# A change to a kernel

A Trainium2 kernel in Tile for eight cores. Each change is traced through the code before it is run; then its result is given, and at the end why.

## The inputs

From the reference program:

~~~python
kernel_name = 'mk_seq_preln_d1_jaxref_r4_bf00db'
~~~

The reference program's inputs, by name, type and shape, before any split over the cores:

~~~text
L0_attn_x: bfloat16 [1, 4096, 256]
L0_attn_rms_w: bfloat16 [256]
L0_attn_W_in: bfloat16 [256, 1024]
L0_attn_conv_w: bfloat16 [512, 1, 4]
L0_attn_conv_b: bfloat16 [512]
L0_attn_W_x: bfloat16 [512, 544]
L0_attn_W_dt: bfloat16 [512, 512]
L0_attn_A_log: bfloat16 [512, 16]
L0_attn_W_out: bfloat16 [512, 256]
L0_ffn_w1: bfloat16 [8, 256, 704]
L0_ffn_w3: bfloat16 [8, 256, 704]
L0_ffn_w2: bfloat16 [8, 704, 256]
~~~

## The kernel

This version passes the check below.

~~~python
import numpy as np
from contextlib import ExitStack
import concourse.tile as tile
from concourse import mybir, bass
from concourse.masks import make_identity
ALU = mybir.AluOpType
AF = mybir.ActivationFunctionType
BF = mybir.dt.bfloat16
F32 = mybir.dt.float32
G8 = [list(range(8))]
EPS = 1e-5
T = 512
H = 256
NS = 8
NCH = 8
def input_shard_spec():
    return {"L0_attn_A_log": (("core_a", "core_b"), "hbm"), "L0_attn_W_dt": (None, ("core_a", "core_b"))}
def kernel(tc, ins, outs):
    nc = tc.nc
    x_d = ins["L0_attn_x"]
    out = outs[0]
    tri = np.zeros((8, 8), np.float32)
    for r in range(8):
        tri[r, :r] = 1.0
    tri_d = nc.inline_tensor(tri, name="tri")
    with ExitStack() as st:
        const = st.enter_context(tc.tile_pool(name="const", bufs=1))
        work = st.enter_context(tc.tile_pool(name="work", bufs=2))
        dram = st.enter_context(tc.tile_pool(name="dram", bufs=1, space=bass.MemoryType.DRAM))
        ps_ = st.enter_context(tc.tile_pool(name="psum", bufs=1, space=bass.MemoryType.PSUM))
        big = st.enter_context(tc.tile_pool(name="big", bufs=2))
        sm = st.enter_context(tc.tile_pool(name="sm", bufs=2))
        def psum(tag, dtype=F32, shape=(128, T)):
            return ps_.tile(list(shape), dtype, name="ps_" + tag, tag=tag, bufs=2 if tag in ("A", "bx") else 1)
        fa = [big.tile([128, 2816], BF, name=f"fa{i}", tag="w13", bufs=4) for i in range(3)]
        fb = [big.tile([128, 1536], BF, name=f"fb{i}", tag="w2", bufs=4) for i in range(3)]
        xb = big.tile([128, 2048], BF, name="xb", tag="wT")
        gb = [big.tile([128, 2048], BF, name=f"gb{i}", tag="G") for i in range(2)]
        dts = big.tile([128, 8, T], BF, name="dts", tag="ae", bufs=3)
        uTs = big.tile([128, 8, T], BF, name="uTs", tag="ae", bufs=3)
        Mxt = big.tile([128, 8, T], BF, name="Mxt", tag="ae", bufs=3)
        def carve(buf, off, shape):
            v = buf[:, off:off + int(np.prod(shape))]
            pat = {1: "p a -> p a", 2: "p (a b) -> p a b", 3: "p (a b c) -> p a b c"}[len(shape)]
            return v.rearrange(pat, **dict(zip("abc"[:len(shape)], shape)))
        pid = nc.sync.partition_id()
        x_sb = carve(xb, 0, (4, 256))
        nc.sync.dma_start(out=x_sb.rearrange("i (pb par) d -> i pb (par d)", pb=2),
                          in_=x_d[0, bass.ds(pid * T, T), :].rearrange("(pb i par) d -> i pb (par d)", pb=2, par=2))
        xh_sb = carve(xb, 1024, (256,))
        nc.vector.memset(xh_sb, 0.0)
        nc.sync.dma_start(out=xh_sb[0:3, :], in_=x_d[0, bass.ds((pid + 7) % 8 * T + (T - 3), 3), :])
        def load(eng, t, src):
            eng.dma_start(out=t, in_=src)
            return t
        kp = "(k p) c -> p k c"
        wx = carve(fa[0], 0, (4, 544))
        wx_d = ins["L0_attn_W_x"][:, :].rearrange(kp, p=128)
        load(nc.scalar, wx[:, 0:2], wx_d[:, 0:2])
        alog = load(nc.scalar, const.tile([128, NS], BF, name="alog")[:], ins["L0_attn_A_log"][:, :])
        cw = load(nc.scalar, const.tile([128, 4, 4], BF, name="cw")[:], ins["L0_attn_conv_w"][:, :, :].rearrange("(b p) o k -> p b (o k)", p=128))
        load(nc.scalar, wx[:, 2:4], wx_d[:, 2:4])
        msk = const.tile([128, 8], F32, name="msk")
        nc.sync.dma_start(out=msk[:], in_=tri_d[bass.ds(pid, 1), :].rearrange("a b -> (a b)").partition_broadcast(128))
        rmsw = load(nc.sync, const.tile([128, 2], BF, name="rmsw")[:], ins["L0_attn_rms_w"][:].rearrange("(k p) -> p k", p=128))
        wdt = load(nc.sync, carve(fa[0], 2176, (4, 128)), ins["L0_attn_W_dt"][:, :].rearrange(kp, p=128))
        win = load(nc.sync, carve(fa[1], 0, (2, 1024)), ins["L0_attn_W_in"][:, :].rearrange(kp, p=128))
        cb = load(nc.sync, const.tile([128, 4], BF, name="cb")[:], ins["L0_attn_conv_b"][:].rearrange("(b p) -> p b", p=128))
        xF = const.tile([128, 4, 256], BF, name="xF")
        xv = x_d[0].rearrange("(m kk r t) d -> kk r t m d", m=4, kk=2, r=8)
        for kk in range(2):
            nc.sync.dma_start(out=xF[kk * 64:(kk + 1) * 64], in_=xv[kk, bass.ds(pid, 1)].rearrange("a t m d -> (a t) m d"))
        wo = load(nc.sync, const.tile([128, 4, 256], BF, name="wo")[:], ins["L0_attn_W_out"][:, :].rearrange(kp, p=128))
        ident = const.tile([128, 128], BF, name="ident")
        make_identity(nc, ident[:])
        def diag(o, src, n):
            nc.gpsimd.affine_select(o, src.unsqueeze(2).to_broadcast([128, n, 128]), [[0, n], [1, 128]],
                                    ALU.is_equal, 0.0, base=0, channel_multiplier=-1)
        ord_ = st.enter_context(ExitStack())
        ET = mybir.EngineType
        ord_.enter_context(tc.manual_schedule(engines={ET.Activation, ET.DVE, ET.PE, ET.Pool, ET.SP}))
        half = const.tile([128, 4], F32, name="half")
        nc.vector.memset(half[:], -0.5)
        zero = const.tile([128, T], BF, name="zero")
        nc.vector.memset(zero[:], 0.0)
        def keep_warm(n, tag="m"):
            ps = psum(tag)
            for _ in range(n):
                nc.tensor.matmul(ps[:], zero[:, 0:128], zero[:], start=True, stop=True)
        keep_warm(8)
        warm = const.tile([128, 1], F32, name="warm")
        nc.scalar.activation(warm[:], half[:, 0:1], AF.Exp)
        negA = const.tile([128, NS], F32, name="negA")
        nc.scalar.activation(negA[:], alog, AF.Exp)
        nc.scalar.activation(warm[:], half[:, 0:1], AF.Silu)
        def moments(mv, srcs):
            for b, src in enumerate(srcs):
                stt = work.tile([128, 6], F32, name="stt", tag="stt")
                nc.vector.bn_stats(stt[:], src)
                nc.vector.bn_aggr(mv[:, b, :], stt[:])
        def norm_scale(sc, var):
            nc.vector.tensor_scalar(sc, var, 1.0 + EPS, EPS * EPS, ALU.mult, ALU.add)
            nc.gpsimd.tensor_tensor(sc, sc, half[:, 0:sc.shape[1]], ALU.pow)
        wxT = carve(fa[2], 0, (4, T))
        Mxs = carve(fa[1], 2048, (4, 128))
        Mx = Mxt[:]
        for i in range(4):
            tp = psum("A" if i % 2 else "bx", BF)
            for k in range(4):
                nc.tensor.transpose(tp[:, k * 128:(k + 1) * 128], wx[:, k, i * 128:(i + 1) * 128], ident[:])
            nc.scalar.copy(wxT[:, i, :], tp[:])
        ps = psum("g", F32, (128, 4, 128))
        for k in range(4):
            for i in range(4):
                nc.tensor.matmul(ps[:, k, :], wxT[:, i, k * 128:(k + 1) * 128], wdt[:, i, :], start=(i == 0), stop=(i == 3))
        nc.scalar.copy(Mxs, ps[:])
        keep_warm(6, "o")
        Mxv = Mx.rearrange("p r (k c) -> p r k c", k=4)
        srcs = [x_sb[:, b, :] for b in range(4)] + [xh_sb]
        mv = const.tile([128, 5, 2], F32, name="mv")
        sc = const.tile([128, 5], F32, name="sc")
        moments(mv[:, 0:2], srcs[0:2])
        norm_scale(sc[:, 0:2], mv[:, 0:2, 1])
        moments(mv[:, 2:4], srcs[2:4])
        norm_scale(sc[:, 2:4], mv[:, 2:4, 1])
        moments(mv[:, 4:5], srcs[4:5])
        norm_scale(sc[:, 4:5], mv[:, 4:5, 1])
        xn = carve(fb[0], 0, (5, 256))
        def xnorm(b):
            nc.vector.tensor_scalar(xn[:, b, :], srcs[b], mv[:, b, 0:1], sc[:, b:b + 1], ALU.subtract, ALU.mult)
        xnorm(0)
        xnorm(1)
        with tc.collective(replica_groups=G8, shared_outs=[Mx], sems=1) as cc:
            inc = cc.remote_dma_broadcast_einops(Mx, Mxs.rearrange("p k c -> p (k c)"), remote_sem=cc.sems[0], repeat="R p f -> S p R f")
            cc.wait_inc(cc.sems[0], inc, acquire=[Mx])
        xnorm(2)
        xnorm(3)
        nc.vector.tensor_tensor(sc[:, 4:5], sc[:, 4:5], msk[:, 0:1], ALU.mult)
        xnorm(4)
        rwf = const.tile([128, 2], F32, name="rwf")
        nc.vector.tensor_copy(rwf[:], rmsw)
        cwf = const.tile([128, 4, 4], F32, name="cwf")
        nc.vector.tensor_copy(cwf[:], cw)
        cbf = const.tile([128, 4], F32, name="cbf")
        nc.vector.tensor_copy(cbf[:], cb)
        nc.vector.tensor_scalar(negA[:], negA[:], -1.0, None, ALU.mult)
        dcw = carve(fb[2], 0, (12, 128))
        diag(dcw, cw[:, 0:3].rearrange("p b k -> p (b k)"), 12)
        mvF = const.tile([128, 4, 2], F32, name="mvF")
        scF = const.tile([128, 4], F32, name="scF")
        rsF = const.tile([128, 4], F32, name="rsF")
        diagA = const.tile([128, NS, 128], BF, name="diagA")
        diag(diagA[:], negA[:], NS)
        moments(mvF[:, 0:2], [xF[:, m, :] for m in range(2)])
        xnT = carve(fb[1], 0, (2, 3 + T))
        xsp = carve(fa[2], 0, (4, 3 + T))
        xsT = const.tile([128, 4, 2, H], BF, name="xsT")
        for k in range(2):
            tp = psum("m" if k else "y", BF, (128, T + 128))
            for b in range(5):
                nc.tensor.transpose(tp[:, b * 128:(b + 1) * 128], xn[:, b, k * 128:(k + 1) * 128], ident[:])
            o = xnT[:, k, 3:3 + T].rearrange("p (pb i par) -> p pb par i", pb=2, par=2)
            i = tp[:, 0:T].rearrange("p (pb par i) -> p pb par i", pb=2, par=2)
            if k:
                nc.scalar.mul(o, i, rwf[:, k:k + 1])
                nc.scalar.mul(xnT[:, k, 0:3], tp[:, T:T + 3], rwf[:, k:k + 1])
            else:
                nc.vector.tensor_scalar(o, i, rwf[:, k:k + 1], None, ALU.mult)
                nc.vector.tensor_scalar(xnT[:, k, 0:3], tp[:, T:T + 3], rwf[:, k:k + 1], None, ALU.mult)
        keep_warm(4, "o")
        ph = psum("m", F32, (128, 4, 4))
        for c in range(4):
            for k in range(2):
                nc.tensor.matmul(ph[:, c, 0:3], win[:, k, c * 128:(c + 1) * 128], xnT[:, k, 0:3], start=(k == 0), stop=(k == 1))
        nc.vector.tensor_copy(xsp[:, :, 0:3], ph[:, :, 0:3])
        moments(mvF[:, 2:3], [xF[:, 2, :]])
        norm_scale(scF[:, 0:3], mvF[:, 0:3, 1])
        for c in (3, 0, 1, 2):
            ps = psum("bx" if c % 2 else "A")
            for k in range(2):
                nc.tensor.matmul(ps[:], win[:, k, c * 128:(c + 1) * 128], xnT[:, k, 3:3 + T], start=(k == 0), stop=(k == 1))
            if c == 3:
                nc.vector.tensor_copy(xsp[:, c, 3:3 + T], ps[:])
            else:
                nc.scalar.copy(xsp[:, c, 3:3 + T], ps[:])
        xnF = carve(gb[0], 0, (4, 256))
        xnFT = carve(gb[1], 0, (2, T))
        xln = const.tile([128, 4, 256], BF, name="xln")
        cv = carve(gb[0], 1024, (2, T))
        nc.vector.tensor_scalar(cv[:, 0, :], xsp[:, 3, 0:T], cwf[:, 3, 0:1], None, ALU.mult)
        for k in range(1, 4):
            nc.vector.tensor_scalar(cv[:, 1, :], xsp[:, 3, k:k + T], cwf[:, 3, k:k + 1], None, ALU.mult)
            nc.vector.tensor_tensor(cv[:, 0, :], cv[:, 0, :], cv[:, 1, :], ALU.add)
        moments(mvF[:, 3:4], [xF[:, 3, :]])
        norm_scale(scF[:, 3:4], mvF[:, 3:4, 1])
        nc.vector.tensor_scalar(rsF[:], mvF[:, :, 1], EPS, None, ALU.add)
        nc.gpsimd.tensor_tensor(rsF[:], rsF[:], half[:, 0:4], ALU.pow)
        for m in range(4):
            nc.vector.tensor_scalar(xnF[:, m, :], xF[:, m, :], mvF[:, m, 0:1], scF[:, m:m + 1], ALU.subtract, ALU.mult)
        def act_silu(c, src):
            nc.scalar.activation(xsT[:, c], src.rearrange("q (p two) -> q two p", two=2), AF.Silu, bias=cbf[:, c:c + 1])
        for c in range(3):
            ps = psum("A" if c % 2 else "bx")
            for k in range(4):
                nc.tensor.matmul(ps[:], dcw[:, c * 4 + k, :], xsp[:, c, k:k + T], start=(k == 0), stop=(k == 3))
            act_silu(c, ps[:])
            if c == 1:
                act_silu(3, cv[:, 0, :])
        def gate_t(k):
            tp = psum("o" if k else "g", BF)
            for m in range(4):
                nc.tensor.transpose(tp[:, m * 128:(m + 1) * 128], xnF[:, m, k * 128:(k + 1) * 128], ident[:])
            nc.vector.tensor_scalar(xnFT[:, k, :], tp[:], rwf[:, k:k + 1], None, ALU.mult)
        for k in range(2):
            gate_t(k)
        BCs = const.tile([128, 8, 64], BF, name="BCs")
        BCr = const.tile([128, 8, 64], BF, name="BCr")
        dtr = const.tile([128, 8, 2, 3, 128], BF, name="dtr")
        uTr = const.tile([128, 8, 4, 128], BF, name="uTr")
        psb = psum("m", F32, (128, 4, 32))
        for b in range(4):
            for k in range(4):
                nc.tensor.matmul(psb[:, b, :], xsT[:, k, b % 2, b // 2 * 128:(b // 2 + 1) * 128], wx[:, k, 512:544], start=(k == 0), stop=(k == 3))
        for j in range(2):
            nc.vector.tensor_copy(BCs[:, j, :].rearrange("p (bc b n) -> p bc b n", bc=2, b=4),
                                  psb[:].rearrange("p b (bc j n) -> p j bc b n", bc=2, j=2)[:, j])
        nc.vector.tensor_copy(BCs[:, 2:8, :].rearrange("p (c j) f -> p c (j f)", c=3),
                              BCs[:, 0:2, :].rearrange("p j f -> p (j f)").unsqueeze(1).to_broadcast([128, 3, 128]))
        dts_, uTs_ = (t[:].rearrange("p d f -> p (d f)").rearrange("p (pb d f) -> p pb d f", pb=2, d=8) for t in (dts, uTs))
        us = {}
        def both(t, pb, cc):
            return [t[:, pb, 4 * cc + j:4 * cc + j + 3:2, :] for j in range(2)]
        def dt(pb, cc):
            ps = psum("A" if cc else "bx", F32, (128, 2, H))
            for i in range(2):
                for k in range(4):
                    nc.tensor.matmul(ps[:, i, :], Mxv[:, 4 * cc + 2 * i, k, :], xsT[:, k, :, pb * 128:(pb + 1) * 128], start=(k == 0), stop=(k == 3))
            nc.scalar.activation(both(dts_, pb, cc)[0], ps[:], AF.Softplus)
        def dt_dup(pb, cc):
            a, b = both(dts_, pb, cc)
            nc.vector.tensor_copy(b, a)
        def u_mul(pb, cc):
            u = us[pb, cc] = carve(gb[1], 1024 + cc * T, (2, 2, 128)) if pb else work.tile([128, 2, 2, 128], BF, name="u", tag="u")[:]
            nc.vector.tensor_tensor(u, both(dts_, pb, cc)[0].rearrange("p i (a h) -> p i a h", a=2),
                                    xsT[:, 2 * cc:2 * cc + 2, :, pb * 128:(pb + 1) * 128], ALU.mult)
        def u_t(pb, cc):
            tp = psum("ymgo"[2 * pb + cc], BF, (128, 2, H))
            for i in range(2):
                for par in range(2):
                    nc.tensor.transpose(tp[:, i, par * 128:(par + 1) * 128], us[pb, cc][:, i, par, :], ident[:])
            a, b = both(uTs_, pb, cc)
            nc.vector.tensor_copy(a, tp[:])
            nc.vector.tensor_copy(b, a)
        resT = const.tile([128, 4, T], BF, name="resT")
        gps = {}
        def gate(c):
            ps = psum(("bx", "bx", "y", "m")[c])
            for k in range(2):
                nc.tensor.matmul(ps[:], win[:, k, 512 + c * 128:512 + (c + 1) * 128], xnFT[:, k, :], start=(k == 0), stop=(k == 1))
            th = work.tile([128, T], F32, name="thg", tag="thg", bufs=4)
            nc.scalar.activation(th[:], ps[:], AF.Tanh, scale=0.5)
            gps[c] = ps, th
        def gate_mul(c):
            ps, th = gps[c]
            nc.vector.scalar_tensor_tensor(resT[:, c, :], th[:], 1.0, ps[:], ALU.add, ALU.mult)
        a2a = "R P S F -> S P R F"
        def exchange(o, i):
            with tc.collective(replica_groups=G8, shared_outs=[o], sems=1) as cc:
                inc = cc.remote_dma_broadcast_einops(o, i, remote_sem=cc.sems[0], rearrange=a2a)
                cc.wait_inc(cc.sems[0], inc, acquire=[o])
        Ct = const.tile([128, 2, 128], BF, name="Ct")
        ct = const.tile([128, 2, 128], BF, name="ct")
        BB = const.tile([128, 8, 34], BF, name="BB")
        cbe = const.tile([128, 8, 2, NS], F32, name="cbe")
        cbs = const.tile([128, 8, 2], F32, name="cbs")
        def blocks(o, par):
            return BCr[:, :, o:o + 32].rearrange("p s (pb par n) -> p s pb par n", pb=2, par=2)[:, :, :, par, :]
        dBs = {}
        def diag_b(s, part):
            if part == 0:
                dBs[s] = big.tile([128, 34, 128], BF, name="dB", tag="dB")
            a, b = ((0, 16), (16, 34))[part]
            diag(dBs[s][:, a:b], BB[:, s, a:b], b - a)
        exchange(BCr[:], BCs[:])
        nc.vector.tensor_scalar(wo, wo, 0.5, None, ALU.mult)
        dt(0, 0)
        dt(0, 1)
        ins_ = [v for pb in range(2) for v in (dtr[:, :, pb, 0:2, :].rearrange("p s a h -> p s (a h)"),
                                               uTr[:, :, 2 * pb:2 * pb + 2, :].rearrange("p s b d -> p s (b d)"))]
        with tc.collective(replica_groups=G8, shared_outs=ins_, sems=4) as cc:
            incs = {}
            def send(i, src):
                incs[i] = cc.remote_dma_broadcast_einops(ins_[i], src, remote_sem=cc.sems[i], rearrange=a2a)
            dt_dup(0, 0)
            u_mul(0, 0)
            dt_dup(0, 1)
            send(0, dts_[:, 0])
            u_mul(0, 1)
            dt(1, 0)
            u_t(0, 0)
            u_t(0, 1)
            dt(1, 1)
            send(1, uTs_[:, 0])
            nc.vector.tensor_copy(Ct[:].rearrange("p pb (s r) -> p pb s r", s=8),
                                  BCr[:, :, 32:64].rearrange("p s (pb r) -> p pb s r", pb=2))
            nc.vector.tensor_copy(BB[:, :, 0:16].rearrange("p s (pb n) -> p s pb n", pb=2), blocks(0, 1))
            nc.vector.tensor_copy(BB[:, :, 16:32].rearrange("p s (pb n) -> p s pb n", pb=2), blocks(0, 0))
            nc.vector.tensor_tensor(cbe[:], blocks(0, 0), blocks(32, 0), ALU.mult)
            tp = psum("A", BF, (128, 2, 128))
            for pb in range(2):
                nc.tensor.transpose(tp[:, pb, :], Ct[:, pb, :], ident[:])
            dt_dup(1, 0)
            dt_dup(1, 1)
            send(2, dts_[:, 1])
            diag_b(0, 0)
            gate(0)
            u_mul(1, 0)
            u_mul(1, 1)
            nc.vector.tensor_copy(ct[:], tp[:])
            scr = dram.tile([128, H], BF, name="scr")
            nc.sync.dma_start(out=scr[:], in_=ct[:].rearrange("p a b -> p (a b)"))
            u_t(1, 0)
            u_t(1, 1)
            for c in range(1, 4):
                gate(c)
            send(3, uTs_[:, 1])
            nc.vector.reduce_sum(cbs[:], cbe[:], axis=mybir.AxisListType.X)
            nc.vector.tensor_copy(BB[:, :, 32:34], cbs[:])
            diag_b(0, 1)
            for i in range(4):
                cc.wait_inc(cc.sems[i], incs[i], acquire=[ins_[i]])
        cbcs, wTs, aes, Gs, bxs, hs, hps, ys_, ysns, yrs, w13_, w2_ = ({} for _ in range(12))
        def load_c(s):
            t = cbcs[s] = big.tile([128, 2, NS, H], BF, name="cbc", tag="cbc")
            for par in range(2):
                nc.sync.dma_start(out=t[:, par].rearrange("p n t -> p (n t)"),
                                  in_=scr[s * 16 + par * 8:s * 16 + par * 8 + 8, :].rearrange("a t -> (a t)").partition_broadcast(128))
        load_c(0)
        load_c(1)
        def later_ln(m):
            nc.gpsimd.tensor_scalar(xln[:, m, :], xF[:, m, :], mvF[:, m, 0:1], rsF[:, m:m + 1], ALU.subtract, ALU.mult)
        def pair_dt(s):
            e, o, eo = (dtr[:, s, :, a, :].rearrange("p s pb h -> p (s pb) h") for a in range(3))
            nc.vector.tensor_tensor(eo, e, o, ALU.add)
            nc.vector.memset(dtr[:, s, 0, 2, 0:1], 1e30)
        def odd_decay(s, g):
            if g == 0:
                wTs[s] = big.tile([128, 2, NS, 128], BF, name="wT", tag="wT")
            sl = slice(4 * g, 4 * g + 4)
            for pb in range(2):
                ps = psum("A")
                nc.tensor.matmul(ps[:], dtr[:, s, pb, 1, :], diagA[:, sl, :].rearrange("p a b -> p (a b)"), start=True, stop=True)
                nc.scalar.activation(wTs[s][:, pb, sl, :].rearrange("p a b -> p (a b)"), ps[:], AF.Exp)
        def odd_times_u(s, g):
            t = wTs[s][:, :, 4 * g:4 * g + 4, :]
            nc.vector.tensor_tensor(t, t, uTr[:, s, 0:4:2, :].unsqueeze(2).to_broadcast([128, 2, 4, 128]), ALU.mult)
        def decays(s, g, between=None):
            if g == 0:
                aes[s] = big.tile([128, 2, NS, H], BF, name="ae", tag="ae", bufs=3)
                Gs[s] = big.tile([128, NS, H], BF, name="G", tag="G")
            for n in range(4 * g, 4 * g + 4):
                if between and n % 4 in between:
                    between[n % 4]()
                nc.scalar.activation(aes[s][:, :, n, :].rearrange("p a (pb h) -> p pb a h", pb=2), dtr[:, s, :, 0:3:2, :], AF.Exp, scale=negA[:, n:n + 1])
            sl = slice(4 * g, 4 * g + 4)
            nc.gpsimd.tensor_tensor(Gs[s][:, sl, :], aes[s][:, 0, sl, :], cbcs[s][:, 0, sl, :], ALU.mult)
        def bx(s, g):
            n0 = 2 * g
            t = bxs[s, g] = psum("bx", F32, (128, 2, H))
            for pb in range(2):
                nc.tensor.matmul(t[:, :, pb * 128:(pb + 1) * 128], uTr[:, s, pb * 2 + 1, :], dBs[s][:, pb * 8 + n0:pb * 8 + n0 + 2, :], start=(pb == 0), stop=False, skip_group_check=True)
            for pb in range(2):
                for j in range(2):
                    nc.tensor.matmul(t[:, j, pb * 128:(pb + 1) * 128], wTs[s][:, pb, n0 + j, :], dBs[s][:, 16 + pb * 8 + n0 + j, :], start=False, stop=(s == 0 and pb == 1 and j == 1), skip_group_check=True)
            if s:
                nc.tensor.matmul(t[:, :, 0], ident[:], a0h[s][:, n0:n0 + 2], start=False, stop=True, skip_group_check=True)
        a0h, ghs = {}, {}
        a0 = const.tile([128, NCH, NS], F32, name="a0")
        dt0 = const.tile([128, NCH], F32, name="dt0")
        def first_decays():
            nc.vector.tensor_tensor(dt0[:], dtr[:, :, 0, 0, 0], dtr[:, :, 0, 1, 0], ALU.add)
            nc.vector.tensor_tensor(a0[:], dt0[:].unsqueeze(2).to_broadcast([128, NCH, NS]), negA[:].unsqueeze(1).to_broadcast([128, NCH, NS]), ALU.mult)
        def carry(s, gg):
            sl = slice(4 * gg, 4 * gg + 4)
            if gg == 0:
                a0h[s] = work.tile([128, NS], BF, name="a0h", tag="a0h")
            nc.vector.tensor_tensor(a0h[s][:, sl], a0[:, s, sl], hs[s - 1, gg][:, :, H - 1], ALU.mult)
        def scans(s, g):
            gg, n0 = g // 2, 2 * g
            if g % 2 == 0:
                hs[s, gg] = sm.tile([128, 4, H], BF, name="h", tag=f"h{gg}")
            h = hs[s, gg]
            k = g % 2 * 2
            return nc.vector.tensor_tensor_scan(h[:, k:k + 2, :].rearrange("p n t -> p (n t)"), aes[s][:, 1, n0:n0 + 2, :].rearrange("p n t -> p (n t)"),
                                         bxs[s, g][:].rearrange("p n t -> p (n t)"), 0.0, ALU.mult, ALU.add)
        def first_gh(s, gg):
            gh = ghs[s, gg] = sm.tile([128, 4, H], BF, name="gh", tag="gh")
            sl = slice(4 * gg, 4 * gg + 4)
            if s:
                nc.gpsimd.tensor_tensor(gh[:, :, 0], hs[s - 1, gg][:, :, H - 1], Gs[s][:, sl, 0], ALU.mult)
            else:
                nc.gpsimd.memset(gh[:, :, 0:1], 0.0)
        def times_c(s, gg, j0=0, j1=4):
            if j0 == 0:
                hps[s, gg] = sm.tile([128, 4, H], BF, name="hc", tag="hc"), ghs[s, gg]
            sl, j = slice(4 * gg + j0, 4 * gg + j1), slice(j0, j1)
            h, (hc, gh) = hs[s, gg], hps[s, gg]
            nc.vector.tensor_tensor(hc[:, j], h[:, j], cbcs[s][:, 1, sl, :], ALU.mult)
            nc.vector.tensor_tensor(gh[:, j, 1:H], h[:, j, 0:H - 1], Gs[s][:, sl, 1:H], ALU.mult)
        def y_acc(s, gg, j0=0, j1=4):
            if gg == 0 and j0 == 0:
                y = ys_[s] = psum("y", F32, (128, 2, H))
                for pb in range(2):
                    nc.tensor.matmul(y[:, 0, pb * 128:(pb + 1) * 128], uTr[:, s, pb * 2, :], dBs[s][:, 32 + pb, :], start=(pb == 0), stop=False, skip_group_check=True)
            y = ys_[s]
            hc, gh = hps[s, gg]
            for par, o in ((1, hc), (0, gh)):
                for j in range(j0, j1):
                    nc.tensor.matmul(y[:, par, :], ident[:], o[:, j, :], start=False, stop=(gg == 1 and j == 3), skip_group_check=True)
        def y_send(s, before=None):
            ysn = sm.tile([128, 8, 32, 2], BF, name="ysn", tag="ysn")
            yr = yrs[s] = sm.tile([128, 8, 64], BF, name="yr", tag="yr", bufs=3)
            with tc.collective(replica_groups=G8, shared_outs=[yr[:]], sems=1) as cc:
                if before:
                    before()
                nc.scalar.copy(ysn[:], ys_[s][:].rearrange("p par (r i) -> p r i par", r=8))
                inc = cc.remote_dma_broadcast_einops(yr[:], ysn[:].rearrange("p r i a -> p r (i a)"), remote_sem=cc.sems[0], rearrange=a2a)
                cc.wait_inc(cc.sems[0], inc, acquire=[yr[:]])
        def follow(d, after):
            tc.add_manual_dep(d.ins, after.ins.name, mybir.DependencyInfo(mybir.DependencyClass.Sync, mybir.DependencyReason.DATA), reason="behind the exchange")
        def behind(after, loads):
            for o, i in loads:
                d = nc.sync.dma_start(out=o, in_=i)
                follow(d, after)
        def load_up(e, after):
            t = w13_[e] = big.tile([128, 2816], BF, name="w13", tag="w13", bufs=4)
            behind(after, ((carve(t, 0, (2, 704)), ins["L0_ffn_w1"][e].rearrange("(k p) f -> p k f", p=128)),
                           (carve(t, 1408, (2, 704)), ins["L0_ffn_w3"][e].rearrange("(k p) f -> p k f", p=128))))
        def load_down(e, after):
            t = w2_[e] = big.tile([128, 6, 256], BF, name="w2", tag="w2", bufs=4)
            behind(after, ((t[:, 0:5, :], ins["L0_ffn_w2"][e, 0:640, :].rearrange("(k p) f -> p k f", p=128)),
                           (t[64:128, 5, :], ins["L0_ffn_w2"][e, 640:704, :])))
        F = {"oo": psum("o", F32, (128, 2, 256))}
        def geo(u):
            m, kks = u
            return m, kks, 64 * len(kks), slice(kks[0] * 64, kks[-1] * 64 + 64)
        def ffn_res(u):
            m, kks, n, ts = geo(u)
            pso = F["o", u] = psum("bx", F32, (128, 256))[0:n] if m == 3 else F["oo"][:, m % 2, :]
            nc.tensor.matmul(pso, ident[:, ts], xF[:, m, :], start=True, stop=False, skip_group_check=True)
            nc.tensor.matmul(pso, ident[:, ts], xln[:, m, :], start=False, stop=False, skip_group_check=True)
        def ffn_in(u):
            m, kks, n, ts = geo(u)
            ys = sm.tile([128, 4, len(kks), 64], BF, name="ys", tag="ys", bufs=1)
            yz = sm.tile([128, 4, n], BF, name="yz", tag="yz", bufs=1)
            for i, kk in enumerate(kks):
                yv = yrs.pop(2 * m + kk)[:].rearrange("p (c j) t -> p j c t", j=2)
                nc.vector.tensor_tensor(ys[:, :, i, :], yv[:, 0], yv[:, 1], ALU.add)
            nc.vector.tensor_tensor(yz[:], ys[:].rearrange("p c k t -> p c (k t)"), resT[:, :, m * 128 + ts.start:m * 128 + ts.stop], ALU.mult)
            for c in range(4):
                nc.tensor.matmul(F["o", u], yz[:, c, :], wo[:, c, :], start=False, stop=(c == 3), skip_group_check=True)
        def ffn_stats(u):
            n = geo(u)[2]
            F["st", u] = work.tile([128, 6], F32, name="stt2", tag="stt2")[0:n]
            nc.vector.bn_stats(F["st", u], F["o", u])
        def ffn_norm(u):
            m, kks, n, ts = geo(u)
            mv2 = F["mv", u] = work.tile([128, 1, 2], F32, name="mv2", tag="mv2")[0:n]
            rs2 = F["rs", u] = work.tile([128, 1], F32, name="rs2", tag="rs2")[0:n]
            nc.vector.bn_aggr(mv2[:, 0, :], F["st", u])
            nc.gpsimd.tensor_scalar(rs2, mv2[:, :, 1], EPS, None, ALU.add)
            nc.gpsimd.tensor_tensor(rs2, rs2, half[0:n, 0:1], ALU.pow)
            if len(kks) == 2:
                nb = F["nb", u] = work.tile([128, 1], F32, name="nb", tag="nb")
                nc.gpsimd.tensor_scalar(nb[:], mv2[:, 0, 0:1], rs2, -1.0, ALU.mult, ALU.mult)
        def ffn_norm2(u, tag="m"):
            m, kks, n, ts = geo(u)
            xf = sm.tile([128, 256], BF, name="xf", tag="xf", bufs=1)[0:n]
            if len(kks) == 1:
                nc.vector.tensor_scalar(xf, F["o", u], F["mv", u][:, 0, 0:1], F["rs", u], ALU.subtract, ALU.mult)
            else:
                nc.scalar.activation(xf, F["o", u], AF.Identity, bias=F["nb", u][:], scale=F["rs", u])
            tp = F["t", u] = psum(tag, BF, (128, 2, n))
            for k in range(2):
                nc.tensor.transpose(tp[:, k, :], xf[:, k * 128:(k + 1) * 128], ident[0:n, 0:n])
        def ffn_x(u):
            F["x", u] = sm.tile([128, 2, geo(u)[2]], BF, name="xfT", tag="xfT")
            nc.scalar.copy(F["x", u][:], F["t", u][:])
        def ffn_up(u, f0, f1, tags=("g", "m"), tanh=True):
            m, kks, n, ts = geo(u)
            x = F["x", u]
            gp, up = (psum(t, F32, (128, f1 - f0, n)) for t in tags)
            for i, ps in ((0, gp), (1, up)):
                for f in range(f0, f1):
                    for a, kk in enumerate(kks):
                        c = slice(a * 64, a * 64 + 64)
                        for k in range(2):
                            o = i * 1408 + k * 704 + (576 if f == 5 else f * 128)
                            nc.tensor.matmul(ps[:, f - f0, c], w13_[2 * m + kk][:, o:o + 128], x[:, k, c], start=(k == 0), stop=(k == 1))
            F["u", u, f0] = gp, up
            if tanh:
                ffn_tanh(u, f0, f1)
        def ffn_tanh(u, f0, f1):
            th = F["th", u, f0] = sm.tile([128, f1 - f0, geo(u)[2]], F32, name="th", tag="th")
            nc.scalar.activation(th[:], F["u", u, f0][0][:], AF.Tanh, scale=0.5)
        def ffn_gate(u, f0, f1):
            m, kks, n, ts = geo(u)
            gp, th = F["u", u, f0][0], F["th", u, f0]
            sg = sm.tile([128, f1 - f0, n], BF, name="sg", tag="sg")
            nc.vector.scalar_tensor_tensor(sg[:], th[:], 1.0, gp[:], ALU.add, ALU.mult)
            F["g", u, f0] = sg
        def ffn_hidden(u, f0, f1):
            m, kks, n, ts = geo(u)
            hT = F["h", u, f0] = sm.tile([128, f1 - f0, n], BF, name="hT", tag="hT", bufs=3)
            nc.vector.scalar_tensor_tensor(hT[:], F["u", u, f0][1][:], 0.5, F["g", u, f0][:], ALU.mult, ALU.mult)
        def ffn_sum(u, f0, f1):
            m, kks, n, ts = geo(u)
            hT = F["h", u, f0]
            for f in range(f0, f1):
                kr = slice(64 if f == 5 else 0, 128)
                for a, kk in enumerate(kks):
                    c = slice(a * 64, a * 64 + 64)
                    nc.tensor.matmul(F["o", u][c, :], hT[kr, f - f0, c], w2_[2 * m + kk][kr, f, :], start=False, stop=(f == 5), skip_group_check=True)
        def ffn_down(u, f0, f1):
            ffn_gate(u, f0, f1)
            ffn_hidden(u, f0, f1)
            ffn_sum(u, f0, f1)
        def out_tiles(u):
            m, kks, n, ts = geo(u)
            oall = (carve(big.tile([128, 4096], BF, name="oall2", tag="cbc"), 0, (8, 256)) if m == 3
                    else carve(big.tile([128, 4352], BF, name="oall2", tag="dB"), 0, (8, 256)) if m == 2
                    else sm.tile([128, 8, 256], BF, name="oall", tag="oall", bufs=1))[0:n]
            return sm.tile([128, 256], BF, name="osb", tag="osb")[0:n], oall
        def out_send(cc, u, sem, tiles):
            osb, oall = tiles
            nc.scalar.copy(osb, F["o", u])
            return cc.remote_dma_broadcast_einops(oall, osb, remote_sem=sem, repeat="R p f -> S p R f")
        def store(u, tiles, after=None, part=(0, 1)):
            m, kks, n, ts = geo(u)
            for a, kk in enumerate(kks):
                if a not in part:
                    continue
                t0 = (2 * m + kk) * T
                d = nc.sync.dma_start(out=out[0, t0:t0 + T, :].rearrange("(r t) d -> t r d", r=8), in_=tiles[1][a * 64:(a + 1) * 64])
                if after:
                    follow(d, after)
        def ffn_out(u):
            t = out_tiles(u)
            with tc.collective(replica_groups=G8, shared_outs=[t[1]], sems=1, stream="out") as cc:
                inc = out_send(cc, u, cc.sems[0], t)
                cc.wait_inc(cc.sems[0], inc, acquire=[t[1]])
            return t
        pair = (0, 1)
        tick = const.tile([128, NCH], BF, name="tick")
        pair_dt(slice(0, 1))
        odd_decay(0, 0)
        first_decays()
        gate_mul(0)
        gate_mul(1)
        odd_times_u(0, 0)
        gate_mul(2)
        gate_mul(3)
        diag_b(1, 0)
        diag_b(1, 1)
        first_gh(0, 0)
        first_gh(0, 1)
        decays(0, 0)
        odd_decay(0, 1)
        keep_warm(4, "g")
        bx(0, 0)
        bx(0, 1)
        decays(0, 1)
        nc.scalar.activation(a0[:], a0[:], AF.Exp)
        for m in range(4):
            later_ln(m)
        for g in range(2):
            odd_decay(1, g)
        for s in range(NCH):
            nx = s + 1 < NCH
            u_in = (s // 2 - 1, pair) if s >= 2 and s % 2 == 0 else None
            u_mid = (s // 2 - 1, pair) if s >= 3 and s % 2 == 1 else None
            u_end = (s // 2 - 2, pair) if s >= 4 and s % 2 == 0 else None
            if s:
                y_send(s - 1)
            if s >= 6:
                sent = nc.gpsimd.memset(tick[:, s:s + 1], 0.0)
            scans(s, 0)
            if s == 0:
                odd_times_u(0, 1)
            if u_end:
                ffn_gate(u_end, 0, 3)
                ffn_hidden(u_end, 0, 3)
            bx(s, 2)
            if u_end:
                ffn_sum(u_end, 0, 3)
                ffn_up(u_end, 3, 6, tanh=False)
            mark = scans(s, 1)
            if s >= 6:
                mark = sent
            if s == 0:
                pair_dt(slice(1, NCH))
            bx(s, 3)
            if s == 0:
                times_c(s, 0)
            if nx:
                odd_times_u(s + 1, 0)
            if u_mid:
                ffn_stats(u_mid)
                ffn_norm(u_mid)
                if nx:
                    diag_b(s + 1, 1)
            if nx:
                decays(s + 1, 0, u_end and {2: lambda: ffn_tanh(u_end, 3, 6)})
            for e in {0: (), 4: (3, 4), 5: (5,)}.get(s, (s if s > 5 else s - 1,)):
                load_up(e, mark)
            for e in {0: (), 5: (4, 5), 6: (), 7: (6, 7)}.get(s, (s - 1,)):
                load_down(e, mark)
            if s:
                times_c(s, 0)
            y_acc(s, 0)
            if nx:
                carry(s + 1, 0)
                decays(s + 1, 1, u_mid and {2: lambda: ffn_norm2(u_mid), 3: lambda: ffn_x(u_mid)})
                first_gh(s + 1, 0)
            elif u_mid:
                ffn_norm2(u_mid)
                ffn_x(u_mid)
                ffn_up(u_mid, 0, 3)
            scans(s, 2)
            if nx:
                bx(s + 1, 0)
            if u_end:
                ffn_gate(u_end, 3, 6)
            if u_mid and nx:
                ffn_up(u_mid, 0, 3)
            scans(s, 3)
            if nx:
                bx(s + 1, 1)
                odd_times_u(s + 1, 1)
            if u_end:
                ffn_hidden(u_end, 3, 6)
            if not nx:
                times_c(s, 1, 0, 2)
                y_acc(s, 1, 0, 2)
            if s + 2 < NCH:
                odd_decay(s + 2, 0)
                if not u_in:
                    odd_decay(s + 2, 1)
            if u_end:
                ffn_sum(u_end, 3, 6)
                t_end = ffn_out(u_end)
                if s < 6:
                    store(u_end, t_end)
            if nx:
                times_c(s, 1)
                y_acc(s, 1)
                carry(s + 1, 1)
            if u_in and s + 2 < NCH:
                odd_decay(s + 2, 1)
            if s + 2 < NCH:
                load_c(s + 2)
                diag_b(s + 2, 0)
            if nx:
                first_gh(s + 1, 1)
            if s + 2 < NCH and not u_in:
                diag_b(s + 2, 1)
            if u_in:
                ffn_res(u_in)
                ffn_in(u_in)
        u2, ua, ub = (2, pair), (3, (0,)), (3, (1,))
        def last_y():
            times_c(7, 1, 2, 4)
            y_acc(7, 1, 2, 4)
        y_send(7, last_y)
        sent = nc.gpsimd.memset(tick[:, 0:1], 0.0)
        ffn_res(ua)
        ffn_in(ua)
        ffn_up(u2, 3, 6, ("A", "A"))
        ffn_res(ub)
        ffn_gate(u2, 0, 3)
        ffn_hidden(u2, 0, 3)
        ffn_stats(ua)
        ffn_norm(ua)
        store((1, pair), t_end, sent)
        ffn_sum(u2, 0, 3)
        keep_warm(2)
        ffn_norm2(ua)
        ffn_x(ua)
        ffn_in(ub)
        tl = [out_tiles(u) for u in (u2, ua, ub)]
        with tc.collective(replica_groups=G8, shared_outs=[t[1] for t in tl], sems=3, stream="out") as cc:
            ffn_gate(u2, 3, 6)
            ffn_hidden(u2, 3, 6)
            ffn_sum(u2, 3, 6)
            ffn_stats(ub)
            ffn_norm(ub)
            inc = out_send(cc, u2, cc.sems[0], tl[0])
            ffn_up(ua, 0, 6)
            ffn_norm2(ub, "y")
            ffn_x(ub)
            keep_warm(1, "A")
            ffn_gate(ua, 0, 6)
            ffn_hidden(ua, 0, 6)
            ffn_up(ub, 0, 3, ("A", "A"))
            ffn_up(ub, 3, 6, ("y", "g"))
            ffn_sum(ua, 0, 6)
            cc.wait_inc(cc.sems[0], inc, acquire=[tl[0][1]])
            store(u2, tl[0], part=(0,))
            inca = out_send(cc, ua, cc.sems[1], tl[1])
            ffn_gate(ub, 0, 3)
            ffn_gate(ub, 3, 6)
            ffn_hidden(ub, 0, 3)
            ffn_hidden(ub, 3, 6)
            ffn_sum(ub, 0, 3)
            ffn_sum(ub, 3, 6)
            incb = out_send(cc, ub, cc.sems[2], tl[2])
            store(u2, tl[0], nc.gpsimd.memset(tick[:, 1:2], 0.0), part=(1,))
            cc.wait_inc(cc.sems[1], inca, acquire=[tl[1][1]])
            store(ua, tl[1])
            cc.wait_inc(cc.sems[2], incb, acquire=[tl[2][1]])
            store(ub, tl[2])
        ord_.close()
~~~

## The check

Each version is built for the chip and then run in the instruction-level simulator with its race detector on. The run must end, and the outputs must be finite and agree with the reference within bounds. A version can fail by a data race, a semaphore race, a deadlock, NaN or inf, wrong values, a read of memory that it has not written, or a refusal by the build. The simulator fills memory that was never written with NaN and refuses most reads of bytes that still belong to an earlier tile. Tile gives a tile its slot at its first write; tiles of one tag take their slots in the order in which the code first writes them, while other ready work may be reordered; a deadlock over slots is found when the kernel is built. The race detector takes semaphore waits and drains, with what follows from them, as order. Queue order serves between TensorE's matmuls and transposes, except in the row-tile case below; on another engine it does not order a compute instruction's write after an earlier compute instruction's read, whatever the distance. It also counts as data races, when nothing orders them, two engines on one PSUM bank and 32-partition quadrant, reads included; two matmuls from different row tiles of one tiling mode into one bank and quadrant; and two Pool instructions in which different Q7 cores both read or both write the same 16 partitions, the cores being counted from each operand's start partition. A wait on an engine's compute instruction covers its earlier compute instructions. Most reads of SBUF or PSUM bytes last written under another tensor's name are refused, padding included.

## Change 1, to the kernel above

~~~diff
--- before.py
+++ after.py
@@ -137,6 +137,9 @@
         xnorm(3)
         nc.vector.tensor_tensor(sc[:, 4:5], sc[:, 4:5], msk[:, 0:1], ALU.mult)
         xnorm(4)
+        mask = const.tile([128, 32], BF, name="mask")
+        with nc.allow_low_precision("one nonzero term"):
+            nc.vector.reduce_sum(mask[:], ident[:].rearrange("p (q i) -> p i q", q=4), axis=mybir.AxisListType.X)
         rwf = const.tile([128, 2], F32, name="rwf")
         nc.vector.tensor_copy(rwf[:], rmsw)
         cwf = const.tile([128, 4, 4], F32, name="cwf")
@@ -278,9 +281,10 @@
         dBs = {}
         def diag_b(s, part):
             if part == 0:
-                dBs[s] = big.tile([128, 34, 128], BF, name="dB", tag="dB")
+                dBs[s] = big.tile([128, 34, 32], BF, name="dB", tag="dB")
             a, b = ((0, 16), (16, 34))[part]
-            diag(dBs[s][:, a:b], BB[:, s, a:b], b - a)
+            nc.gpsimd.tensor_tensor(dBs[s][:, a:b], BB[:, s, a:b].unsqueeze(2).to_broadcast([128, b - a, 32]),
+                                    mask[:].unsqueeze(1).to_broadcast([128, b - a, 32]), ALU.mult)
         exchange(BCr[:], BCs[:])
         nc.vector.tensor_scalar(wo, wo, 0.5, None, ALU.mult)
         dt(0, 0)
@@ -368,10 +372,14 @@
             n0 = 2 * g
             t = bxs[s, g] = psum("bx", F32, (128, 2, H))
             for pb in range(2):
-                nc.tensor.matmul(t[:, :, pb * 128:(pb + 1) * 128], uTr[:, s, pb * 2 + 1, :], dBs[s][:, pb * 8 + n0:pb * 8 + n0 + 2, :], start=(pb == 0), stop=False, skip_group_check=True)
+                for q in range(4):
+                    P, o = slice(32 * q, 32 * q + 32), pb * 128 + 32 * q
+                    nc.tensor.matmul(t[:, :, o:o + 32], uTr[P, s, pb * 2 + 1, :], dBs[s][P, pb * 8 + n0:pb * 8 + n0 + 2, :], start=(o == 0), stop=False, skip_group_check=True)
             for pb in range(2):
                 for j in range(2):
-                    nc.tensor.matmul(t[:, j, pb * 128:(pb + 1) * 128], wTs[s][:, pb, n0 + j, :], dBs[s][:, 16 + pb * 8 + n0 + j, :], start=False, stop=(s == 0 and pb == 1 and j == 1), skip_group_check=True)
+                    for q in range(4):
+                        P, o = slice(32 * q, 32 * q + 32), pb * 128 + 32 * q
+                        nc.tensor.matmul(t[:, j, o:o + 32], wTs[s][P, pb, n0 + j, :], dBs[s][P, 16 + pb * 8 + n0 + j, :], start=False, stop=(s == 0 and j == 1 and o == 224), skip_group_check=True)
             if s:
                 nc.tensor.matmul(t[:, :, 0], ident[:], a0h[s][:, n0:n0 + 2], start=False, stop=True, skip_group_check=True)
         a0h, ghs = {}, {}
@@ -411,7 +419,9 @@
             if gg == 0 and j0 == 0:
                 y = ys_[s] = psum("y", F32, (128, 2, H))
                 for pb in range(2):
-                    nc.tensor.matmul(y[:, 0, pb * 128:(pb + 1) * 128], uTr[:, s, pb * 2, :], dBs[s][:, 32 + pb, :], start=(pb == 0), stop=False, skip_group_check=True)
+                    for q in range(4):
+                        P, o = slice(32 * q, 32 * q + 32), pb * 128 + 32 * q
+                        nc.tensor.matmul(y[:, 0, o:o + 32], uTr[P, s, pb * 2, :], dBs[s][P, 32 + pb, :], start=(o == 0), stop=False, skip_group_check=True)
             y = ys_[s]
             hc, gh = hps[s, gg]
             for par, o in ((1, hc), (0, gh)):
@@ -528,8 +538,7 @@
         def out_tiles(u):
             m, kks, n, ts = geo(u)
             oall = (carve(big.tile([128, 4096], BF, name="oall2", tag="cbc"), 0, (8, 256)) if m == 3
-                    else carve(big.tile([128, 4352], BF, name="oall2", tag="dB"), 0, (8, 256)) if m == 2
-                    else sm.tile([128, 8, 256], BF, name="oall", tag="oall", bufs=1))[0:n]
+                    else sm.tile([128, 8, 256], BF, name="oall", tag="oall", bufs=2))[0:n]
             return sm.tile([128, 256], BF, name="osb", tag="osb")[0:n], oall
         def out_send(cc, u, sem, tiles):
             osb, oall = tiles
~~~

### Trace

1. The hunks, in order:
 - Hunk 1: new `mask` tile, 128×32 bf16, tag "mask" in pool `const`, written by a VectorE `reduce_sum` of `ident`.
 - Hunk 2: `diag_b` gives tag "dB" the shape 34×32 in place of 34×128, and builds it with a Pool multiply in place of `affine_select`.
 - Hunk 3: `bx` splits each diagonal matmul into four with K=32, into the same PSUM tile of tag "bx", columns `o:o+32`.
 - Hunk 4: `y_acc` makes the same split into tag "y".
 - Hunk 5: `out_tiles` moves the m=2 tile from tag "dB" of `big` to tag "oall" of `sm`, now with bufs=2.

2. Mask operands. `ident[:].rearrange("p (q i) -> p i q", q=4)` has shape [128,32,4], and the sum over X leaves [128,32]. Entry [p,i] sums ident[p,32q+i] for q=0..3, which is 1 when p mod 32 equals i and 0 otherwise. Each output has at most one nonzero term, so bf16 is exact, and the reduction is wrapped in `allow_low_precision`. `ident` is written by `make_identity` much earlier, under its own name. VectorE reading and writing SBUF is legal. The first reader of `mask` is `diag_b(0, 0)`, far below, on Pool; Tile supplies the semaphore. This hunk closes.

3. Pool multiply in `diag_b`. For part 0, a=0 and b=16: the output is [128,16,32], `BB[:, s, 0:16]` is broadcast over 32, and `mask` is broadcast over 16. For part 1, rows 16..33 give [128,18,32]. All operands lie in SBUF and start at partition 0, so core k serves the same 16 partitions in each. The last trip, s=7, has the same shapes. Does any row go unwritten? Parts 0 and 1 cover 0..33, and `bx` reads rows pb*8+n0 (0..15) and 16+pb*8+n0+j (16..31), while `y_acc` reads rows 32 and 33. All are covered.

4. Values of the split. For block q, row p=32q+i of dB holds B[p] in column i only. The K=32 product gives out[m, 32q+i] = uTr[32q+i, m]·B[32q+i], which is what the full diagonal gave in column 32q+i. Columns o run 0, 32, 64, 96 for pb=0 and 128, 160, 192, 224 for pb=1, together covering all 256. The arithmetic is right if the writes land.

5. Flags in `bx(0, 0)`. The tile (128,2,256) fp32 is 2048 bytes, exactly one bank. `start=(o == 0)` is true only at pb=0, q=0. That matmul clears the bits of the whole bank over four quadrants, since the output has M=128. The later seven find clear bits on their own columns and overwrite. The wTs matmuls then add. For s=0 the stop comes at j=1, o=224, the last one; for s>0 the a0h matmul carries it. In queue order the sums would be right, so the accumulation bits are not the trouble.

6. Does queue order hold between these matmuls? In the first group the instructions are:
 - q=0: operands `uTr[0:32, s, 1, :]` and `dBs[s][0:32, 0:2, :]`, so the row tile starts at 0.
 - q=1: partitions 32:64, row tile at 32.
 - q=2: 64:96, row tile at 64.
 - q=3: 96:128, row tile at 96.

 The Trainium skill's TensorE page says the row position comes from where the operands start in SBUF, at 0/32/64/96, so all four are legal. It also says that matmuls in distinct row groups run concurrently, starting about 4 ns apart. K=32 with M=128 is one tiling mode, 32 rows by 128 columns, for all four.

7. Where do they write? All four write `t[:, :, o:o+32]`: partitions 0..127, all four quadrants, of the one bank the tile owns. Columns 0..31 and 32..63 of each half are disjoint, but the bank is the unit. The Trainium skill's PSUM page states that different row tiles cannot access the same PSUM bank at the same time, that software must synchronise them, and that two TensorE writes from different row tiles of one mode into one bank and quadrant raise the collision. It reports the error at four or more fp32 columns per matmul; here each writes 64 columns in the first group and 32 in the others.

8. Is there anything between q=0 and q=1 that orders them? The loop body holds only the matmul; no semaphore wait, drain or other engine's instruction stands between the trips. Tile gives two TensorE instructions queue order only, and different row tiles writing one bank are the named exception to its protection. The check likewise takes queue order between TensorE's matmuls and transposes "except in the row-tile case below". A completion order of matmuls does not help, since the accesses themselves overlap. The pair q=0, q=1 of `bx(0, 0)` is therefore unordered on one bank and quadrant.

9. Other trips meet the same condition. In the wTs group, q=3 of j=0 (row tile 96) is followed by q=0 of j=1 (row tile 0), again in one bank. A middle trip, `bx(4, 2)`, and the last, `bx(7, 3)`, repeat it. In `y_acc`, the first reached call being s=0, gg=0, four row tiles write `y[:, 0, ...]` in the single "y" bank.

10. Output tiles. u=(0,pair) and (1,pair) take the two "oall" slots in the loop, and u2 reuses the first slot after the store of u=(0,pair), which is issued at s=4. The store of (1,pair) reads the other slot. No cycle of slots shows. Space: "dB" falls from 8704 to 2176 bytes per buffer, two buffers, saving 13056; "oall" adds 4096 and `mask` 64 bytes. The total shrinks.

11. Weighing. Shapes, flags, mask contents and space all hold, so neither a build refusal nor an unwritten read precedes the run. The unordered row tiles occur on every schedule, at the first `bx` call, before any output exists. Wrong sums could follow on silicon, but the race detector would name the conflict first. The forecast is a data race: a PSUM bank conflict between matmuls of different row tiles.

Verdict before the run: it fails with a data race (chance of passing: 4 in 100).

### Result

The version failed with a data race.

~~~text
concourse.bass_interp.WorkerRaceCondition: Worker process crashed during simulation: 1 (exit code 1), 2 (exit code 1), 4 (exit code 1), 5 (exit code 1), 6 (exit code 1), 7 (exit code 1), 8 (exit code 1)
Worker 1 raised bass_rust.PsumBankConflict: PSUM bank conflict (core 0): PE WRITE(ps_bx_588) and the earlier PE WRITE(ps_bx_588) both use PSUM bank 1, partitions 0-31, and nothing orders them: the earlier instruction is PE instruction #358 and engine PE is only synchronized with PE instructions through #344. PSUM collision: two Tensor Engine matmuls from different row tiles (stationary operands at SBUF partitions 0 and 32, tiling mode 32x128) write the same PSUM bank quadrant (partitions 0-127 and 0-127) without ordering. The PE array runs different row tiles of one tiling mode concurrently; o [cut]
Prior Instruction I-589 :  PE Matmult wait:S[Pool_88]>=11 out=[dt.float32@ps_bx_588_set:[[512, 128], [256, 2], [1, 32]]] in=[dt.bfloat16@dB_488_set:[[1088, 32], [1, 64]], dt.bfloat16@uTr_382_set+128:[[4096, 32], [1, 128]]] start_tensor_calc=True stop_tensor_calc=False tile_size=(32, 128) tile_position=(0, 0) ldweights=False  layer=timed_kernel
Current Instruction I-590 :  PE Matmult out=[dt.float32@ps_bx_588_set+32:[[512, 128], [256, 2], [1, 32]]] in=[dt.bfloat16@dB_488_set+34816:[[1088, 32], [1, 64]], dt.bfloat16@uTr_382_set+131200:[[4096, 32], [1, 128]]] start_tensor_calc=False stop_tensor_calc=False tile_size=(32, 128) tile_position=(32, 0) ldweights=False  layer=timed_kernel
Prior Instruction Traceback:
File "kernel.py", line 579, in kernel
bx(0, 0)
File "kernel.py", line 377, in bx
nc.tensor.matmul(t[:, :, o:o + 32], uTr[P, s, pb * 2 + 1, :], dBs[s][P, pb * 8 + n0:pb * 8 + n0 + 2, :], start=(o == 0), stop=False, skip_group_check=True)
~~~

## Trying a fix

Steps 6 to 8 already found this fault. The message's I-589 and I-590 are the q=0 and q=1 matmuls of `bx(0, 0)`, tile positions (0, 0) and (32, 0), mode 32x128, both in bank 1 through `ps_bx_588`. The repair tried here orders each change of row tile within one PSUM tile, also in the wTs group and `y_acc`.

~~~diff
--- before.py
+++ after.py
@@ -372,15 +372,27 @@
             n0 = 2 * g
             t = bxs[s, g] = psum("bx", F32, (128, 2, H))
-            for pb in range(2):
-                for q in range(4):
-                    P, o = slice(32 * q, 32 * q + 32), pb * 128 + 32 * q
-                    nc.tensor.matmul(t[:, :, o:o + 32], uTr[P, s, pb * 2 + 1, :], dBs[s][P, pb * 8 + n0:pb * 8 + n0 + 2, :], start=(o == 0), stop=False, skip_group_check=True)
-            for pb in range(2):
-                for j in range(2):
-                    for q in range(4):
-                        P, o = slice(32 * q, 32 * q + 32), pb * 128 + 32 * q
-                        nc.tensor.matmul(t[:, j, o:o + 32], wTs[s][P, pb, n0 + j, :], dBs[s][P, 16 + pb * 8 + n0 + j, :], start=False, stop=(s == 0 and j == 1 and o == 224), skip_group_check=True)
+            turn = None
+            for q in range(4):
+                P = slice(32 * q, 32 * q + 32)
+                for pb in range(2):
+                    o = pb * 128 + 32 * q
+                    mm = nc.tensor.matmul(t[:, :, o:o + 32], uTr[P, s, pb * 2 + 1, :], dBs[s][P, pb * 8 + n0:pb * 8 + n0 + 2, :], start=(o == 0), stop=False, skip_group_check=True)
+                    if turn:
+                        follow(mm, turn)
+                for pb in range(2):
+                    o = pb * 128 + 32 * q
+                    for j in range(2):
+                        mm = nc.tensor.matmul(t[:, j, o:o + 32], wTs[s][P, pb, n0 + j, :], dBs[s][P, 16 + pb * 8 + n0 + j, :], start=False, stop=(s == 0 and j == 1 and o == 224), skip_group_check=True)
+                        if turn:
+                            follow(mm, turn)
+                if q < 3:
+                    turn = next_turn(mm)
             if s:
                 nc.tensor.matmul(t[:, :, 0], ident[:], a0h[s][:, n0:n0 + 2], start=False, stop=True, skip_group_check=True)
+        hop = const.tile([128, 1], BF, name="hop")
+        def next_turn(mm):
+            d = nc.vector.memset(hop[:], 0.0)
+            follow(d, mm)
+            return d
         a0h, ghs = {}, {}
         a0 = const.tile([128, NCH, NS], F32, name="a0")
@@ -419,8 +431,14 @@
             if gg == 0 and j0 == 0:
                 y = ys_[s] = psum("y", F32, (128, 2, H))
-                for pb in range(2):
-                    for q in range(4):
-                        P, o = slice(32 * q, 32 * q + 32), pb * 128 + 32 * q
-                        nc.tensor.matmul(y[:, 0, o:o + 32], uTr[P, s, pb * 2, :], dBs[s][P, 32 + pb, :], start=(o == 0), stop=False, skip_group_check=True)
+                turn = None
+                for q in range(4):
+                    P = slice(32 * q, 32 * q + 32)
+                    for pb in range(2):
+                        o = pb * 128 + 32 * q
+                        mm = nc.tensor.matmul(y[:, 0, o:o + 32], uTr[P, s, pb * 2, :], dBs[s][P, 32 + pb, :], start=(o == 0), stop=False, skip_group_check=True)
+                        if turn:
+                            follow(mm, turn)
+                    if q < 3:
+                        turn = next_turn(mm)
             y = ys_[s]
             hc, gh = hps[s, gg]
~~~

Each row tile now finishes, a VectorE memset waits for its last matmul, and the next row tile waits for that memset. The first matmul alone clears the bank, and each column receives its first write before its additions. All new edges point backward in program order, so no cycle arises. The risks are how Tile treats manual edges on matmuls and a second fault in the output slots. Space barely changes; passing is likelier than not. Chance of passing: 77 in 100.

The patched version passed the check.

The pass confirms that ordering each change of row tile is enough for the check, and that the mask values and sums agree with the reference; it was not run on a chip. The patch cures the fault in `bx` and `y_acc` and keeps the 32-wide diagonals. It gives up the overlap of row tiles, and 120 VectorE memsets hold later VectorE work behind TensorE. No run tested the `y_acc` hunk alone.

## Why change 1 failed

The Trainium skill's PSUM page decides the case: different row tiles may not write one bank and quadrant at the same time, and software has to order them. Before the change, each of these matmuls used all 128 rows, so they formed one tile and queue order served.

A chip would be harmed (not run): the page measures error 1004 at four or more fp32 columns per matmul, and these write 64 or 32.

The trace in hindsight. The forecast was right, and steps 6 to 8 decided it. Recounted and correct: 64 columns in the first group against 32 in the others, seven later matmuls after the one start, and the 13056 bytes saved on "dB". The failing run stopped before it could settle the mask values of step 2 or the sums of steps 4 and 5. The patched version keeps all of these and passed, which bears them out, with the matmuls issued row tile by row tile. The conflict that step 9 expects in `y_acc` was never shown by a run; the patched version orders it as well.

To carry over. When a matmul is split along its contraction into slices that start at different ones of partitions 0, 32, 64 and 96, check that the slices do not write one PSUM bank and quadrant without a wait or an explicit drain between them: disjoint columns and queue order do not protect different row tiles of one tiling mode.
